# A change to a kernel

A Trainium2 kernel in raw Bass. Each change is traced through the code before it is run; then its result is given, and at the end why.

## The inputs

The reference program's inputs, by name, type and shape:

~~~text
L0_attn_x: float32 [8, 512, 128]
L0_attn_Wq: float32 [128, 128]
L0_attn_bq: float32 [128]
L0_attn_Wk: float32 [128, 128]
L0_attn_bk: float32 [128]
L0_attn_Wv: float32 [128, 128]
L0_attn_bv: float32 [128]
L0_attn_temperature: float32 [16, 1, 1]
L0_ffn_wqkv: float32 [2, 128, 1536]
L0_ffn_q_scale: float32 [2, 64]
L0_ffn_k_scale: float32 [2, 64]
L0_ffn_wo: float32 [2, 512, 128]
L0_ffn_ln_g: float32 [2, 128]
L0_ffn_ln_b: float32 [2, 128]
L0_ffn_w1: float32 [2, 128, 682]
L0_ffn_b1: float32 [2, 682]
L0_ffn_w2: float32 [2, 341, 128]
L0_ffn_b2: float32 [2, 128]
L0_c: float32 [8, 128]
L0_wmod: float32 [128, 768]
~~~

## The kernel

This version passes the check below. Parts that the changes do not touch are left out, as marked.

~~~python
from contextlib import ExitStack
import numpy as np
import concourse.bass as bass
from concourse import mybir
F32 = mybir.dt.float32
F32R = mybir.dt.float32r
BF16 = mybir.dt.bfloat16
ALU = mybir.AluOpType
ACT = mybir.ActivationFunctionType
AX = mybir.AxisListType
P = 128
B, T, D = 8, 512, 128
J = T // P
HA, DA = 16, 8
HQ = 4
L = 2
H, DH, W = 8, 64, 64
INNER = H * DH
PAIRS = H // 2
NW = T // W
HID = (D * 4 * 2) // 3
CH = [P, P, HID - 2 * P]
LN_EPS = 1e-5
NORM_MIN2 = 1e-24
SHIFT2 = 2.0 ** 20
MASKED = -3.0e38
EXP_LN = "natural_log_exp_and_others"
A_BANKS = 3
A_UNITS = [(hh, j, q) for hh in range(HQ) for j in range(J) for q in range(HQ)]
A_ORDER = [("xT", 0), ("xT", 1), "qT", "k", "v"] + A_UNITS
A_USE = {s: i for i, s in enumerate(A_ORDER)}
A_PER = len(A_ORDER) // A_BANKS
B_BANKS = 4
AT_UNITS = [(p, g) for p in range(PAIRS) for g in range(2)]
NU = len(AT_UNITS)
PT_LAG, AV_LAG = 2, 3
PR_SLOTS = 3
def b_order():
    out = [("x2T", 0), ("x2T", 1)]
    for l in range(L):
        for i in range(J):
            out += [("q", l, i), ("k", l, i)]
        for i in range(J):
            out += [("qT", l, i), ("kT", l, i)]
        out += [("v", l, i) for i in range(J)]
        for n in range(NU + AV_LAG):
            for name, lag in (("sim", 0), ("pT", PT_LAG), ("av", AV_LAG)):
                if 0 <= n - lag < NU:
                    out.append((name, l, n - lag))
        out += [("wo", l), ("tok", l), ("lnT", l)]
        for c in range(3):
            out += [("gate", l, c), ("up", l, c)]
        out.append(("w2", l))
    return out + [("yT", 0), ("yT", 1)]
UNITS_AFTER = {("enter",): 3}
for _l in range(L):
    UNITS_AFTER["norm", _l] = 4
    UNITS_AFTER.update({("heads", _l, i): 1 for i in range(J)})
    UNITS_AFTER.update({("v", _l, i): 1 for i in range(J)})
    UNITS_AFTER.update({("att", _l, n): 2 for n in range(7 + _l)})
    UNITS_AFTER["wo", _l] = 0 if _l else 2
    UNITS_AFTER["ln", _l] = 0 if _l else 3
    UNITS_AFTER["down", _l] = 0 if _l else 2
LEAD = 2
LAG = 3
def units_after(*place):
    names = list(UNITS_AFTER)
    if place not in UNITS_AFTER:
        return range(0)
    first = sum(UNITS_AFTER[n] for n in names[:names.index(place)])
    return range(first, first + UNITS_AFTER[place])
assert sum(UNITS_AFTER.values()) == len(A_UNITS)
B_ORDER = b_order()
B_USE = {s: i for i, s in enumerate(B_ORDER)}
assert len(A_ORDER) % A_BANKS == 0 and len(B_ORDER) % B_BANKS == 0
B_PER = len(B_ORDER) // B_BANKS
GROUPS = [(hh, j) for hh in range(HQ) for j in range(J)]
E_RING = 3
X_SLOTS = 3
N_W = 6
N_COLS = 2 + 3 * L + 6 * L + B
LN_CHAIN = 2 + 3
B_CHAIN = (LN_CHAIN + 3) * L
def build(nc, x, wmod, wqkv1, wqkv, wo, w1, w2, cols_in, rows_in_, rotary, out):
    with ExitStack() as ctx:
        def sb(name, shape, dt=F32):
            return ctx.enter_context(nc.sbuf_tensor(name, shape, dt))
        def sem(name):
            return ctx.enter_context(nc.semaphore(name))
        wqkv1_sb = sb("wqkv1_sb", [D, 3, D])
        wq_sb, wk_sb, wv_sb = (wqkv1_sb[:, n, :] for n in range(3))
        wqkv_sb = sb("wqkv_sb", [D, L, 3 * INNER])
        wo_sb = sb("wo_sb", [P, L, PAIRS, D])
        w1_sb = sb("w1_sb", [D, L, 2 * HID])
        w2_sb = sb("w2_sb", [P, L, 3, D])
        cols = sb("cols", [P, N_COLS])
        bq_col, temp_col = cols[:, 0:1], cols[:, 1:2]
        b2_col, lng_col, lnb_col = ([cols[:, 2 + n * L + l:3 + n * L + l] for l in range(L)] for n in range(3))
        b1_col = [[[cols[0:CH[k], n:n + 1] for k in range(3) for n in [2 + 3 * L + (l * 2 + a) * 3 + k]]
                   for a in range(2)] for l in range(L)]
        c_col = cols[:, N_COLS - B:N_COLS]
        rows = sb("rows", [P, 2 * D + 2 * L * DH])
        bk_bc, bv_bc = rows[:, 0:D], rows[:, D:2 * D]
        scale_bc = rows[:, 2 * D:].rearrange("p (w l d) -> p l w d", w=2, l=L)
        rot = sb("rot", [P, L, J, 2, 2, DH])
        gate_bc = sb("gate_bc", [P, 2, B, D])
        mod_col = sb("mod_col", [D, B, 4])
        cT = sb("cT", [D, 3, B])
        ident = sb("ident", [P, P])
        ident_h = sb("ident_h", [P, P], BF16)
        mask = sb("mask", [P, 8 * 2 * W], BF16)
        x_sb = sb("x_sb", [P, X_SLOTS, J, D])
        stats, mv = sb("stats", [P, J, 6]), sb("mv", [P, J, 2])
        stats1, mv1 = sb("stats1", [P, J, 6]), sb("mv1", [P, J, 2])
        var1, logs1, rstd1, tmp1 = (sb(n, [P, J]) for n in ("var1", "logs1", "rstd1", "tmp1"))
        var_e, logs, rstd0, tmp4 = (sb(n, [P, J]) for n in ("var_e", "logs", "rstd0", "tmp4"))
        qT = sb("qT", [D, J, P])
        hi, lo = sb("hi", [P, 2, J, D], F32R), sb("lo", [P, 2, J, D], F32R)
        k_rows = sb("k_rows", [P, HQ, HQ, T], F32R)
        v_rows = sb("v_rows", [P, HQ, T], F32R)
        neg_max = sb("neg_max", [P, len(A_UNITS)])
        z = sb("z", [P, len(A_UNITS)])
        rz = sb("rz", [P, len(A_UNITS)])
        E = sb("E", [P, E_RING, HQ, T])
        kf = E[:, 0, 0:2, :].rearrange("p n (j f) -> p n j f", j=J)
        hT = E[:, 0, 2, :].rearrange("p (j n) -> p j n", j=J)
        xn = E[:, 0, 3, :].rearrange("p (j f) -> p j f", j=J)
        qz = sb("qz", [P, HQ, J, HQ, 32])
        stats2, mv2 = sb("stats2", [P, J, 6]), sb("mv2", [P, J, 2])
        var2, logs2, rstd02, tmp2 = (sb(n, [P, J]) for n in ("var2", "logs2", "rstd02", "tmp2"))
        y = sb("y", [D, T])
        hs = sb("hs", [D, T])
        rot_work = sb("rot_work", [P, 4, INNER])
        xn2 = rot_work[:, 0].rearrange("p (j f) -> p j f", j=J)
        sq, sinp = rot_work[:, 0:2], rot_work[:, 2:4]
        pr = rot_work[:, 0:PR_SLOTS].rearrange("p s (w n) -> p s w n", w=4)
        work = sb("work", [P, 2 * J * INNER])
        qk = work[:, :].rearrange("p (i w n) -> p i w n", i=J, w=2)
        v_al = work[:, 0:J * INNER].rearrange("p (i n) -> p i n", i=J)
# ... lines 140 to 152 left out
        banks = [ctx.enter_context(nc.psum_tensor(f"bank{n}", [P, 512], F32)) for n in range(8)]
        O_BANK = banks[3]
        k_scr = nc.dram_tensor("k_scr", (HQ, HQ, 4, DA, T), F32)
        v_scr = nc.dram_tensor("v_scr", (HQ, HQ, 4, DA, T), F32)
# ... lines 157 to 196 left out
        def a_at(step):
            return A_USE[step] % A_BANKS, A_USE[step] // A_BANKS
        def b_at(step):
            return B_USE[step] % B_BANKS, B_USE[step] // B_BANKS
        credited = a_free + b_free + [rows_in, av_done, parts_out, o_read, stored, ss_ready, rot_sum]
        def passed(eng, s, n):
            eng.wait_ge(s, n + 1)
        def a_take(pe, b, step):
            k, n = a_at(step)
            passed(pe, a_free[k], b * A_PER + n)
            return banks[k], a_full[k]
        def a_see(eng, b, step):
            k, n = a_at(step)
            eng.wait_ge(a_full[k], b * A_PER + n + 1)
            return banks[k], a_free[k]
        def a_done(eng, b, step):
            k, n = a_at(step)
            passed(eng, a_free[k], b * A_PER + n + 1)
        def b_take(pe, b, step, *read):
            k, n = b_at(step)
            need = {k: n}
            for other in read:
                kk, m = b_at(other)
                need[kk] = max(need.get(kk, 0), m + 1)
            for kk, m in need.items():
                passed(pe, b_free[kk], b * B_PER + m)
            return banks[4 + k], b_full[k]
        def b_see(eng, b, step):
            k, n = b_at(step)
            eng.wait_ge(b_full[k], b * B_PER + n + 1)
            return banks[4 + k], b_free[k]
        def b_done(eng, b, *steps):
            need = {}
            for step in steps:
                k, n = b_at(step)
                need[k] = max(need.get(k, 0), n + 1)
            for k, n in need.items():
                passed(eng, b_free[k], b * B_PER + n)
        def stand(eng):
            eng.wait_ge(s_setup, 1)
        def y_done(eng, b, l, half):
            if half:
                b_done(eng, b, ("wo", l))
            elif l:
                b_done(eng, b, ("w2", l - 1))
            else:
                b_done(eng, b, ("x2T", 0), ("x2T", 1))
        block = ctx.enter_context(nc.Block())
        @block.sync
        def _(sp):
            def load(dst, src, s=s_w):
                sp.dma_start(dst, src).then_inc(s, 16)
# ... lines 249 to 260 left out
            def a_load(b):
                sp.dma_start(x_sb[:, b % X_SLOTS], x[b].rearrange("(p j) f -> p j f", j=J)).then_inc(x_loaded, 16)
            def a_parts(b):
                for n, (scr, parts) in enumerate(((k_scr, (hi, hi, lo, lo)), (v_scr, (hi, lo, hi, lo)))):
                    sp.wait_ge(parts_ready, b * 2 + n + 1)
                    for t, part in enumerate(parts):
                        sp.dma_start(scr[:, :, t].rearrange("q h d s -> (q h) d s"),
                                     part[:, n].rearrange("p j f -> p (j f)").bitcast(F32)).then_inc(parts_out, 16)
                passed(sp, parts_out, b * 16 * 8 + 16 * 8)
                for hh in range(HQ):
                    sp.dma_start(k_rows[32 * hh:32 * hh + 32, hh].bitcast(F32),
                                 k_scr[:, hh].rearrange("q t d s -> (t d) q s")).then_inc(rows_in, 16)
                sp.dma_start(v_rows[:].bitcast(F32), v_scr[:].rearrange("q h t d s -> (h t d) q s")).then_inc(rows_in, 16)
            def b_shift_v(b, l):
                b_done(sp, b, ("v", l, J - 1))
                sp.dma_start(v_sh[W:P, :, :], v_al[0:W, :, :]).then_inc(v_shifted, 16)
                sp.dma_start(v_sh[0:W, 1:J, :], v_al[W:P, 0:J - 1, :]).then_inc(v_shifted, 16)
            def b_store(b):
                sp.wait_ge(out_ready, b + 1)
                sp.dma_start(out[b].rearrange("(p j) f -> p j f", j=J), gated).then_inc(stored, 16)
            def batch(b, prep=None):
                if prep is not None:
                    stand(sp)
                    passed(sp, stored, 16 * b)
                    a_load(prep)
                for l in range(L):
                    b_shift_v(b, l)
                if prep is not None:
                    a_parts(prep)
                b_store(b)
            a_load(0)
# ... lines 292 to 301 left out
        def _(pool):
# ... lines 303 to 318 left out
            def b_rotary(b, l, n):
                i, w = divmod(n, 2)
                b_done(pool, b, ("qk"[w], l, i))
                pool.tensor_tensor(qk[:, i, w, :], qk[:, i, w, :], sinp[:, n % 2, :], ALU.add).then_inc(rot_sum, 1)
            def b_probs(b, l, u):
                pool.wait_ge(rz2_ready, (b * L + l) * NU + u + 1)
                pool.tensor_tensor(pr[:, u % PR_SLOTS], pr[:, u % PR_SLOTS],
                                   rz2[:, u, :].unsqueeze(2).broadcast_to([P, 4, 2 * W]),
                                   ALU.mult).then_inc(pr_ready, 1)
            with pool.Fori(0, B) as b:
                for l in range(L):
                    for n in range(2 * J):
                        b_rotary(b, l, n)
                    for u in range(NU):
                        b_probs(b, l, u)
        @block.scalar
        def _(act):
# ... lines 336 to 339 left out
            def a_rsqrt(b):
                act.wait_ge(a_var, b + 1)
                act.activation(logs[:], var_e[:], ACT.Ln).then_inc(a_log, 1)
                act.wait_ge(a_log, b + 1)
                act.activation(rstd0[:], logs[:], ACT.Exp, scale=-0.5).then_inc(a_rstd, 1)
            def a_modulate(b):
                for n in range(2):
                    stand(act)
                    bank, free = a_see(act, b, ("xT", n))
                    act.activation(hT[:, 2 * n:2 * n + 2], bank[:, 0:2 * P].rearrange("p (j n) -> p j n", j=2),
                                   ACT.Identity, scale=mod_col[:, b, 0:1], bias=mod_col[:, b, 1:2]).then_inc(free, 1)
            def a_queries(b):
                bank, free = a_see(act, b, "qT")
                act.activation(qT[:], bank[:].rearrange("p (j n) -> p j n", j=J), ACT.Identity,
                               bias=bq_col).then_inc(free, 1)
            def a_exp(b, n):
                g, q = divmod(n, HQ)
                bank, free = a_see(act, b, A_UNITS[n])
                act.wait_ge(max_ready, b * len(A_UNITS) + n + 1)
                if q == 0:
                    passed(act, av_done, b * len(GROUPS) + max(g - E_RING + 1, 0))
                act.activation(E[:, g % E_RING, q, :], bank[:], ACT.Exp, bias=neg_max[:, n:n + 1],
                               accum_out=z[:, n:n + 1]).then_inc(free, 1)
            def b_rsqrt(b, l):
                act.wait_ge(b_var, b * L + l + 1)
                act.activation(logs2[:], var2[:], ACT.Ln).then_inc(b_log, 1)
                act.wait_ge(b_log, b * L + l + 1)
                act.activation(rstd02[:], logs2[:], ACT.Exp, scale=-0.5).then_inc(b_rstd, 1)
            def b_enter_rsqrt(b):
                act.wait_ge(x2_var, b + 1)
                act.activation(logs1[:], var1[:], ACT.Ln).then_inc(x2_log, 1)
                act.wait_ge(x2_log, b + 1)
                act.activation(rstd1[:], logs1[:], ACT.Exp, scale=-0.5).then_inc(x2_rstd, 1)
            def b_enter(b):
                y_rows = y[:].rearrange("f (p j) -> f j p", j=J)
                for n in range(2):
                    stand(act)
                    bank, free = b_see(act, b, ("x2T", n))
                    act.activation(y_rows[:, 2 * n:2 * n + 2], bank[:, 0:2 * P].rearrange("p (j n) -> p j n", j=2),
                                   ACT.Identity, scale=mod_col[:, b, 2:3],
                                   bias=mod_col[:, b, 3:4]).then_inc(free, 1)
            def b_shift(b, l, half):
                y_done(act, b, l, half)
                act.activation(hs[0:W, :], y[0:W, :], ACT.Copy).then_inc(hs_low, 1)
            def b_square(b, l, n):
                i, w = divmod(n, 2)
                bank, _ = b_see(act, b, ("qk"[w], l, i))
                passed(act, ss_ready, (b * L + l) * 2 * J + max(n - 1, 0))
                act.activation(sq[:, n % 2], bank[:], ACT.Square).then_inc(sq_ready, 1)
            def b_norm(b, l):
                act.wait_ge(ss_all, b * L + l + 1)
                act.activation(nlog[:], ss[:], ACT.Ln).then_inc(ss_log, 1)
                act.wait_ge(ss_log, b * L + l + 1)
                act.activation(rn[:], nlog[:], ACT.Exp, scale=-0.5).then_inc(ss_rsqrt, 1)
            def b_heads(b, l, i):
                bank, _ = b_see(act, b, ("qT", l, i))
                act.activation(q_bd[0:W, :, 2 * i:2 * i + 2, 0, :],
                               bank[:].rearrange("p (c w t) -> p c w t", c=PAIRS, w=2)[0:W],
                               ACT.Copy).then_inc(q_low, 1)
                bank, free = b_see(act, b, ("kT", l, i))
                act.activation(kT[:, :, W + P * i:W + P * i + P], bank[:].rearrange("p (c t) -> p c t", c=PAIRS),
                               ACT.Copy).then_inc(free, 1)
            def b_values(b, l, i):
                bank, free = b_see(act, b, ("v", l, i))
                act.activation(v_al[:, i, :], bank[:], ACT.Copy).then_inc(free, 1)
            def b_exp(b, l, u):
                bank, free = b_see(act, b, ("sim", l, u))
                act.wait_ge(max2, (b * L + l) * NU + u + 1)
                if u >= PR_SLOTS:
                    b_see(act, b, ("pT", l, u - PR_SLOTS))
                for w in range(4):
                    last = act.activation(pr[:, u % PR_SLOTS, w, :], bank[:, 2 * W * w:2 * W * (w + 1)], ACT.Exp,
                                          bias=neg2[:, u, w:w + 1], accum_out=z2[:, u, w:w + 1])
                last.then_inc(free, 1)
            def b_probsT(b, l, u):
                bank, free = b_see(act, b, ("pT", l, u))
                if l == 0 and u == 0:
                    passed(act, stored, 16 * b)
                if u >= 2:
                    b_see(act, b, ("av", l, u - 2))
                act.activation(prT[:, u % 2], bank[:].rearrange("p (w n) -> p w n", w=4), ACT.Copy).then_inc(free, 1)
            def b_ln(b, l):
                bank, free = b_see(act, b, ("lnT", l))
                act.activation(h2T, bank[:], ACT.Identity, scale=lng_col[l], bias=lnb_col[l]).then_inc(free, 1)
            def b_gelu(b, l, k):
                bank, free = b_see(act, b, ("gate", l, k))
                if k == 2:
                    b_done(act, b, ("up", l, 0))
                act.activation(gel[k % 2][0:CH[k]], bank[0:CH[k]], ACT.Gelu,
                               bias=b1_col[l][1][k]).then_inc(free, 1)
            def a_units(b, *place):
                for n in units_after(*place) if b is not None else ():
                    a_exp(b, n)
            def batch(b, nxt=None, prep=None):
                act.preload_act_table_set(EXP_LN)
                b_enter(b)
                a_units(nxt, "enter")
                for l in range(L):
                    b_shift(b, l, 0)
                    for n in range(2 * J):
                        b_square(b, l, n)
                    a_units(nxt, "norm", l)
                    b_norm(b, l)
                    for i in range(J):
                        b_heads(b, l, i)
                        a_units(nxt, "heads", l, i)
                    for i in range(J):
                        b_values(b, l, i)
                        a_units(nxt, "v", l, i)
                    if l == L - 1 and prep is not None:
                        a_rsqrt(prep)
                    for u in range(NU + PT_LAG):
                        if u < NU:
                            b_exp(b, l, u)
                        if u >= PT_LAG:
                            b_probsT(b, l, u - PT_LAG)
                        a_units(nxt, "att", l, u)
                    a_units(nxt, "wo", l)
                    if l == L - 1 and prep is not None:
                        a_modulate(prep)
                    b_shift(b, l, 1)
                    if l == L - 1 and nxt is not None:
                        b_enter_rsqrt(nxt)
                    b_rsqrt(b, l)
                    if l == L - 1 and prep is not None:
                        a_queries(prep)
                    a_units(nxt, "ln", l)
                    b_ln(b, l)
                    for k in range(3):
                        b_gelu(b, l, k)
                    if l < L - 1:
                        act.preload_act_table_set(EXP_LN)
                    a_units(nxt, "down", l)
            act.preload_act_table_set(EXP_LN)
            a_rsqrt(0)
            a_modulate(0)
            a_queries(0)
            for n in range(len(A_UNITS)):
                a_exp(0, n)
            a_rsqrt(1)
            a_modulate(1)
            a_queries(1)
            b_enter_rsqrt(0)
            with act.Fori(0, B - 2) as b:
                batch(b, b + 1, b + 2)
            batch(B - 2, B - 1)
            batch(B - 1)
        @block.vector
        def _(dve):
            def chained(s, per):
                state = [0, 0]
                def start(b):
                    state[:] = [b * per, 0]
                def link(ins):
                    state[1] += 1
                    ins.then_inc(s, 1)
                    dve.wait_ge(s, state[0] + state[1])
                def end():
                    assert state[1] == per, state
                return start, link, end
            s_start, s_link, _ = chained(s_chain, 0)
            ln_start, ln_link, ln_end = chained(ln_chain, LN_CHAIN)
            split_start, split_link, split_end = chained(split_chain, 2)
            a_start, a_link, a_end = chained(a_chain, len(GROUPS))
            enter_start, enter_link, enter_end = chained(enter_chain, LN_CHAIN)
            b_start, b_link, b_end = chained(b_chain, B_CHAIN)
            for s in credited:
                dve.sem_inc(s, 1)
            s_start(0)
            s_link(dve.memset(qz[:], 0.0))
            s_link(dve.memset(q_bd[:], 0.0))
            s_link(dve.memset(kT[:, :, 0:W], 0.0))
            s_link(dve.memset(hs[W:P, 0:1], 0.0))
            dve.wait_ge(s_silexp, 1)
            s_link(dve.tensor_scalar(cT[:, 1, :], cT[:, 1, :], 1.0, None, ALU.add))
            s_link(dve.reciprocal(cT[:, 2, :], cT[:, 1, :]))
            dve.tensor_tensor(cT[:, 1, :], c_col, cT[:, 2, :], ALU.mult).then_inc(s_sil, 1)
            dve.wait_ge(s_mod, 1)
            m = banks[0][:, 0:4 * B].rearrange("p (m b) -> p m b", m=4)
            s_link(dve.tensor_scalar(mod_col[:, :, 0], m[:, 0], 1.0, None, ALU.add))
            s_link(dve.tensor_copy(mod_col[:, :, 1], m[:, 1]))
            s_link(dve.tensor_scalar(mod_col[:, :, 2], m[:, 2], 1.0, None, ALU.add))
            s_link(dve.tensor_copy(mod_col[:, :, 3], m[:, 3]))
            for n in range(4):
                s_link(dve.tensor_copy(gate_bc[:, :, 2 * n:2 * n + 2, :],
                                       banks[1 + n][:].rearrange("p (b g f) -> p g b f", b=2, g=2)))
            raw = gate_bc[:].rearrange("p g b f -> p (g b f)")
            sign, size = (E[:, n].rearrange("p q s -> p (q s)") for n in range(2))
            s_link(dve.tensor_scalar(sign, raw, 0.0, 2.0, ALU.is_ge, ALU.mult))
            s_link(dve.scalar_tensor_tensor(size, raw, -1.0, raw, ALU.mult, ALU.max))
            s_link(dve.tensor_scalar(size, size, 0.25, None, ALU.max))
            s_link(dve.scalar_tensor_tensor(raw, sign, -1.0, size, ALU.add, ALU.mult))
            dve.wait_ge(s_rot, 16 * L)
            dve.wait_ge(s_w, 16 * N_W)
            for l in range(L):
                for w in range(2):
# ... lines 536 to 543 left out
            dve.wait_ge(s_mask_both, 16)
            dve.tensor_scalar(bk_bc, bk_bc, temp_col, None, ALU.mult).then_inc(s_setup, 1)
            dve.wait_ge(s_setup, 1)
            def var_of(src, stats, mv, var, link, ready):
                for j in range(J):
                    last = dve.bn_stats(stats[:, j, :], src[:, j, :])
                link(last)
                dve.tensor_copy(var, ident[:, 0:J])
                for j in range(J):
                    last = dve.bn_aggr(mv[:, j, :], stats[:, j, :])
                link(last)
                dve.tensor_scalar(var, mv[:, :, 1], LN_EPS, None, ALU.add).then_inc(ready, 1)
            def newton(v, r, t, link):
                link(dve.scalar_tensor_tensor(t, v, -0.5, r, ALU.mult, ALU.mult))
                link(dve.tensor_tensor(t, t, r, ALU.mult))
                link(dve.scalar_tensor_tensor(r, t, 1.5, r, ALU.add, ALU.mult))
            def normalize(dst, src, mv, rstd):
                for j in range(J):
                    last = dve.tensor_scalar(dst[:, j, :], src[:, j, :], mv[:, j, 0:1], rstd[:, j:j + 1],
                                             ALU.subtract, ALU.mult)
                return last
            def a_var_of(b):
                ln_start(b)
                stand(dve)
                dve.wait_ge(x_loaded, 16 * b + 16)
                var_of(x_sb[:, b % X_SLOTS], stats, mv, var_e[:], ln_link, a_var)
            def a_normalize(b):
                dve.wait_ge(a_rstd, b + 1)
                newton(var_e[:], rstd0[:], tmp4[:], ln_link)
                normalize(xn, x_sb[:, b % X_SLOTS], mv, rstd0).then_inc(xn_ready, 1)
                ln_end()
            def a_split(b):
                split_start(b)
                for n, step in enumerate("kv"):
                    bank, free = a_see(dve, b, step)
                    src = bank[:].rearrange("p (j f) -> p j f", j=J)
                    if n == 0:
                        passed(dve, parts_out, b * 16 * 8)
                        dve.scalar_tensor_tensor(kf[:, n], src, temp_col,
                                                 bk_bc.unsqueeze(1).broadcast_to([P, J, D]),
                                                 ALU.mult, ALU.add).then_inc(free, 1)
                    else:
                        dve.tensor_tensor(kf[:, n], src, bv_bc.unsqueeze(1).broadcast_to([P, J, D]),
                                          ALU.add).then_inc(free, 1)
                    a_done(dve, b, step)
                    split_link(dve.tensor_copy(hi[:, n], kf[:, n]))
                    dve.tensor_tensor(lo[:, n], kf[:, n], hi[:, n].bitcast(F32), ALU.subtract).then_inc(parts_ready, 1)
                split_end()
            def a_max(b, n):
                bank, _ = a_see(dve, b, A_UNITS[n])
                dve.tensor_reduce(neg_max[:, n:n + 1], bank[:], AX.X, ALU.max, negate=True).then_inc(max_ready, 1)
            def a_weigh(b, g):
                hh, j = GROUPS[g]
                a_done(dve, b, A_UNITS[HQ * g + HQ - 1])
                a_link(dve.reciprocal(rz[:, HQ * g:HQ * g + HQ], z[:, HQ * g:HQ * g + HQ]))
                if g == 0:
                    a_done(dve, b, "qT")
                dve.tensor_tensor(qz[:, hh, j, :, DA * hh:DA * hh + DA],
                                  qT[:, j, :].rearrange("p (q h d) -> p q h d", q=HQ, h=HQ)[:, :, hh, :],
                                  rz[:, HQ * g:HQ * g + HQ].unsqueeze(2).broadcast_to([P, HQ, DA]),
                                  ALU.mult).then_inc(qz_ready, 1)
            def a_residual(b):
                passed(dve, av_done, b * len(GROUPS) + len(GROUPS))
                dve.tensor_tensor(xn, O_BANK[:].rearrange("p (j f) -> p j f", j=J),
                                  gate_bc[:, 0, b, :].unsqueeze(1).broadcast_to([P, J, D]),
                                  ALU.mult).then_inc(o_read, 1)
                passed(dve, o_read, b + 1)
                xb = x_sb[:, b % X_SLOTS]
                dve.tensor_tensor(xb, xb, xn, ALU.add).then_inc(x2_ready, 1)
                a_end()
            def b_enter_var(b):
                enter_start(b)
                stand(dve)
                dve.wait_ge(x2_ready, b + 1)
                var_of(x_sb[:, b % X_SLOTS], stats1, mv1, var1[:], enter_link, x2_var)
            def b_enter_normalize(b):
                dve.wait_ge(x2_rstd, b + 1)
                newton(var1[:], rstd1[:], tmp1[:], enter_link)
                normalize(xn2, x_sb[:, b % X_SLOTS], mv1, rstd1).then_inc(xn2_ready, 1)
                enter_end()
            def b_shift(b, l, half):
                y_done(dve, b, l, half)
                dve.tensor_copy(hs[W:P, 1:T], y[W:P, 0:T - 1]).then_inc(hs_up, 1)
# ... lines 627 to 641 left out
            def b_norm(b, l):
                passed(dve, ss_ready, (b * L + l + 1) * 2 * J)
                dve.tensor_scalar(ss[:], ss[:], NORM_MIN2, SHIFT2, ALU.max, ALU.mult).then_inc(ss_all, 1)
                dve.wait_ge(ss_rsqrt, b * L + l + 1)
                newton(ss[:], rn[:], nt[:], b_link)
                for i in range(J):
                    passed(dve, rot_sum, (b * L + l) * 2 * J + 2 * i + 2)
                    v = qk[:, i].rearrange("p w (h d) -> p (w h) d", h=H)
                    dve.tensor_tensor(v, v, rn[:, i].rearrange("p w h -> p (w h)").unsqueeze(2)
                                      .broadcast_to([P, 2 * H, DH]), ALU.mult).then_inc(qk_ready, 1)
            def b_heads(b, l, i):
                bank, free = b_see(dve, b, ("qT", l, i))
                dve.wait_ge(q_low, (b * L + l) * J + i + 1)
                dve.tensor_copy(q_bd[W:P, :, 2 * i:2 * i + 2, 1, :],
                                bank[:].rearrange("p (c w t) -> p c w t", c=PAIRS, w=2)[W:P]).then_inc(free, 1)
            def b_pad_v(b, l):
                b_see(dve, b, ("v", l, 0))
                dve.memset(v_sh[0:W, 0, :], 0.0).then_inc(v_pad, 1)
            def b_max(b, l, u):
                bank, _ = b_see(dve, b, ("sim", l, u))
                dve.tensor_reduce(neg2[:, u, :], bank[:].rearrange("p (w n) -> p w n", w=4), AX.X, ALU.max,
                                  negate=True).then_inc(max2, 1)
            def b_sums(b, l, u):
                b_done(dve, b, ("sim", l, u))
                dve.reciprocal(rz2[:, u, :], z2[:, u, :]).then_inc(rz2_ready, 1)
            def b_heads_out(b, l, u):
                p, g = AT_UNITS[u]
                bank, free = b_see(dve, b, ("av", l, u))
                src = bank[:].rearrange("p (w h t) -> p w h t", w=4, h=2)
                dst = oT[:, p, 4 * W * g:4 * W * (g + 1)].rearrange("p (w t) -> p w t", w=4)
                dve.tensor_copy(dst[0:W], src[0:W, :, 0, :])
                dve.tensor_copy(dst[W:P], src[W:P, :, 1, :]).then_inc(free, 1)
            def b_residual(b, l):
                bank, free = b_see(dve, b, ("wo", l))
                y_read(dve, b, l, 0)
                dve.tensor_tensor(y[:], bank[:], y[:], ALU.add).then_inc(free, 1)
            def y_read(dve, b, l, half):
                dve.wait_ge(hs_low, (b * L + l) * 2 + half + 1)
                dve.wait_ge(hs_up, (b * L + l) * 2 + half + 1)
            def b_ln_var(b, l):
                stand(dve)
                bank, _ = b_see(dve, b, ("tok", l))
                var_of(bank[:].rearrange("p (j f) -> p j f", j=J), stats2, mv2, var2[:], b_link, b_var)
            def b_ln(b, l):
                bank, free = b_see(dve, b, ("tok", l))
                src = bank[:].rearrange("p (j f) -> p j f", j=J)
                dve.wait_ge(b_rstd, b * L + l + 1)
                newton(var2[:], rstd02[:], tmp2[:], b_link)
                normalize(hn, src, mv2, rstd02).then_inc(free, 1)
            def b_up(b, l, k):
                bank, free = b_see(dve, b, ("up", l, k))
                b_done(dve, b, ("gate", l, k))
                dve.scalar_tensor_tensor(up[k][0:CH[k]], bank[0:CH[k]], b1_col[l][0][k],
                                         gel[k % 2][0:CH[k]], ALU.add, ALU.mult).then_inc(free, 1)
            def b_down(b, l):
                bank, free = b_see(dve, b, ("w2", l))
                y_read(dve, b, l, 1)
                dve.scalar_tensor_tensor(y[:], bank[:], b2_col[l], y[:], ALU.add, ALU.add).then_inc(free, 1)
            def b_out(b):
                for n in range(2):
                    bank, free = b_see(dve, b, ("yT", n))
                    dve.tensor_tensor(gated[:, 2 * n:2 * n + 2], bank[:, 0:2 * P].rearrange("p (j f) -> p j f", j=2),
                                      gate_bc[:, 1, b, :].unsqueeze(1).broadcast_to([P, 2, D]),
                                      ALU.mult).then_inc(free, 1)
                b_done(dve, b, ("yT", 0), ("yT", 1))
                dve.tensor_tensor(gated, gated, x_sb[:, b % X_SLOTS], ALU.add).then_inc(out_ready, 1)
                b_end()
            def a_unit(b, n):
                if n == 0:
                    a_start(b)
                if n < len(A_UNITS):
                    a_max(b, n)
                if n >= HQ - 1 + LAG - 1 and (n - (HQ - 1 + LAG - 1)) % HQ == 0:
                    a_weigh(b, (n - (HQ - 1 + LAG - 1)) // HQ)
            def a_units(b, *place):
                for n in units_after(*place) if b is not None else ():
                    a_unit(b, n)
            def a_finish(b):
                for n in range(len(A_UNITS), len(A_UNITS) + LAG):
                    a_unit(b, n)
                a_residual(b)
            def batch(b, nxt=None, prep=None):
                a_units(nxt, "enter")
                b_start(b)
                for l in range(L):
                    b_shift(b, l, 0)
                    for n in range(2 * J):
                        b_rotate(b, l, n)
                    a_units(nxt, "norm", l)
                    b_norm(b, l)
                    for i in range(J):
                        b_heads(b, l, i)
                        a_units(nxt, "heads", l, i)
                    b_pad_v(b, l)
                    for i in range(J):
                        a_units(nxt, "v", l, i)
                    if l == L - 1 and prep is not None:
                        a_var_of(prep)
                    for u in range(NU + AV_LAG):
                        if u < NU:
                            b_max(b, l, u)
                        if 1 <= u <= NU:
                            b_sums(b, l, u - 1)
                        if u >= AV_LAG:
                            b_heads_out(b, l, u - AV_LAG)
                        a_units(nxt, "att", l, u)
                        if l == L - 1 and u == NU and nxt is not None:
                            a_finish(nxt)
                            b_enter_var(nxt)
                            if prep is not None:
                                a_normalize(prep)
                    a_units(nxt, "wo", l)
                    b_residual(b, l)
                    b_shift(b, l, 1)
                    if l == L - 1 and nxt is not None:
                        b_enter_normalize(nxt)
                    b_ln_var(b, l)
                    a_units(nxt, "ln", l)
                    b_ln(b, l)
                    if l == L - 1 and prep is not None:
                        a_split(prep)
                    for k in range(3):
                        b_up(b, l, k)
                    a_units(nxt, "down", l)
                    b_down(b, l)
                b_out(b)
            a_var_of(0)
            a_normalize(0)
            a_split(0)
            for n in range(len(A_UNITS)):
                a_unit(0, n)
            a_var_of(1)
            a_finish(0)
            a_normalize(1)
            b_enter_var(0)
            a_split(1)
            b_enter_normalize(0)
            with dve.Fori(0, B - 2) as b:
                batch(b, b + 1, b + 2)
            batch(B - 2, B - 1)
            batch(B - 1)
        @block.tensor
        def _(pe):
            pe.wait_ge(s_c, 32)
            pe.wait_ge(s_sil, 1)
            sil = cT[:, 1, :]
            for n, m in enumerate((1, 0, 4, 3)):
                pe.matmul(banks[0][:, B * n:B * (n + 1)], wmod_sb[:, D * m:D * (m + 1)], sil, start=True, stop=True)
            for b in range(B):
                for n, m in enumerate((2, 5)):
                    o = (b % 2) * 2 * D + n * D
                    last = pe.matmul(banks[1 + b // 2][:, o:o + D], sil[:, b:b + 1].broadcast_to([D, P]),
                                     wmod_sb[:, D * m:D * (m + 1)], start=True, stop=True)
            last.then_inc(s_mod, 1)
            pe.wait_ge(s_setup, 1)
            pe.wait_ge(s_w, 16 * N_W)
            pe.wait_ge(s_ident, 2)
            def a_transpose(b):
                pe.wait_ge(xn_ready, b + 1)
                for n in range(2):
                    bank, full = a_take(pe, b, ("xT", n))
                    for j in range(2):
                        last = pe.transpose(bank[:, P * j:P * (j + 1)], xn[:, 2 * n + j, :], ident[:])
                    last.then_inc(full, 1)
            def a_project(b):
                for n in range(2):
                    a_done(pe, b, ("xT", n))
                bank, full = a_take(pe, b, "qT")
                pe.matmul(bank[:], wq_sb, E[:, 0, 2, :], start=True, stop=True).then_inc(full, 1)
                for step, w in (("k", wk_sb), ("v", wv_sb)):
                    bank, full = a_take(pe, b, step)
                    for j in range(J):
                        last = pe.matmul(bank[:, D * j:D * (j + 1)], hT[:, j, :], w, start=True, stop=True)
                    last.then_inc(full, 1)
            def a_scores(b, n):
                hh, j, q = A_UNITS[n]
                if n == 0:
                    passed(pe, rows_in, (b + 1) * 16 * (HQ + 1))
                bank, full = a_take(pe, b, A_UNITS[n])
                pe.matmul(bank[:], k_rows[:, hh, q, P * j:P * (j + 1)], v_rows[:, q, :],
                          start=True, stop=True).then_inc(full, 1)
            def a_values(b, g):
                hh, j = GROUPS[g]
                pe.wait_ge(qz_ready, b * len(GROUPS) + g + 1)
                if g == 0:
                    passed(pe, o_read, b)
                for q in range(HQ):
                    last = pe.matmul(O_BANK[32 * q:32 * q + 32, :], qz[:, hh, j, q, :], E[:, g % E_RING, q, :],
                                     start=(g == 0), stop=(g == len(GROUPS) - 1))
                last.then_inc(av_done, 1)
            def b_enter(b):
                pe.wait_ge(xn2_ready, b + 1)
                for n in range(2):
                    bank, full = b_take(pe, b, ("x2T", n))
                    for j in range(2):
                        last = pe.transpose(bank[:, P * j:P * (j + 1)], xn2[:, 2 * n + j, :], ident[:])
                    last.then_inc(full, 1)
            def hs_wait(b, l, half):
                pe.wait_ge(hs_low, (b * L + l) * 2 + half + 1)
                pe.wait_ge(hs_up, (b * L + l) * 2 + half + 1)
            def b_project(b, l, i, w):
                bank, full = b_take(pe, b, ("qkv"[w], l, i))
                pe.matmul(bank[:], hs[:, P * i:P * (i + 1)], wqkv_sb[:, l, INNER * w:INNER * (w + 1)],
                          start=True, stop=True).then_inc(full, 1)
            def b_heads(b, l, i):
                pe.wait_ge(qk_ready, (b * L + l) * J + i + 1)
                for w in range(2):
                    bank, full = b_take(pe, b, (("qT", "kT")[w], l, i))
                    for p in range(PAIRS):
                        last = pe.transpose(bank[:, P * p:P * (p + 1)], qk[:, i, w, P * p:P * (p + 1)], ident[:])
                    last.then_inc(full, 1)
            def b_scores(b, l, u):
                p, g = AT_UNITS[u]
                tiles = [(s, l, 2 * g + i) for s in ("qT", "kT") for i in range(2)] if u < 2 else []
                bank, full = b_take(pe, b, ("sim", l, u), *tiles)
                pe.matmul(bank[:], ident_h[:], mask[:, (1 if g else 0) * 512:(2 if g else 1) * 512],
                          start=True, stop=False)
                for w in range(4):
                    n = 4 * g + w
                    last = pe.matmul(bank[:, 2 * W * w:2 * W * (w + 1)], q_bd[:, p, n].rearrange("p h t -> p (h t)"),
                                     kT[:, p, W * n:W * n + 2 * W], start=False, stop=(w == 3))
                last.then_inc(full, 1)
            def b_probsT(b, l, u):
                pe.wait_ge(pr_ready, (b * L + l) * NU + u + 1)
                bank, full = b_take(pe, b, ("pT", l, u))
                for w in range(4):
                    last = pe.transpose(bank[:, P * w:P * (w + 1)], pr[:, u % PR_SLOTS, w, :], ident[:])
                last.then_inc(full, 1)
            def b_values(b, l, u):
                p, g = AT_UNITS[u]
                if u == 0:
                    pe.wait_ge(v_shifted, (b * L + l + 1) * 32)
                    pe.wait_ge(v_pad, b * L + l + 1)
                tiles = [("v", l, i) for i in range(J)] if u == 0 else []
                bank, full = b_take(pe, b, ("av", l, u), ("pT", l, u), *tiles)
                for w in range(4):
                    n = 4 * g + w
                    v = v_al[:, n // 2] if n % 2 else v_sh[:, n // 2]
                    last = pe.matmul(bank[:, P * w:P * (w + 1)], v[:, P * p:P * (p + 1)], prT[:, u % 2, w, :],
                                     start=True, stop=True)
                last.then_inc(full, 1)
            def b_project_out(b, l):
                bank, full = b_take(pe, b, ("wo", l), *(("av", l, u) for u in range(NU)))
                for p in range(PAIRS):
                    last = pe.matmul(bank[:], wo_sb[:, l, p, :], oT[:, p, :], start=(p == 0), stop=(p == PAIRS - 1))
                last.then_inc(full, 1)
            def b_ln_in(b, l):
                hs_wait(b, l, 1)
                bank, full = b_take(pe, b, ("tok", l))
                for i in range(J):
                    last = pe.transpose(bank[:, P * i:P * (i + 1)], hs[:, P * i:P * (i + 1)], ident[:])
                last.then_inc(full, 1)
            def b_ln_out(b, l):
                bank, full = b_take(pe, b, ("lnT", l), ("tok", l))
                for i in range(J):
                    last = pe.transpose(bank[:, P * i:P * (i + 1)], hn[:, i, :], ident[:])
                last.then_inc(full, 1)
            def b_hidden(b, l, k, a):
                bank, full = b_take(pe, b, (("up", "gate")[a], l, k), ("lnT", l))
                o = a * HID + P * k
                pe.matmul(bank[0:CH[k]], w1_sb[:, l, o:o + CH[k]], h2T, start=True, stop=True).then_inc(full, 1)
            def b_down(b, l):
                bank, full = b_take(pe, b, ("w2", l), *(("up", l, k) for k in range(3)))
                for k in range(3):
                    last = pe.matmul(bank[:], w2_sb[0:CH[k], l, k, :], up[k][0:CH[k]], start=(k == 0), stop=(k == 2))
                last.then_inc(full, 1)
            def b_leave(b):
                y_rows = y[:].rearrange("f (p j) -> f j p", j=J)
                for n in range(2):
                    bank, full = b_take(pe, b, ("yT", n), ("w2", L - 1))
                    for j in range(2):
                        last = pe.transpose(bank[:, P * j:P * (j + 1)], y_rows[:, 2 * n + j, :], ident[:])
                    last.then_inc(full, 1)
            def a_unit(b, n):
                if n + LEAD < len(A_UNITS):
                    a_scores(b, n + LEAD)
                if n >= HQ - 1 + LAG and (n - (HQ - 1 + LAG)) % HQ == 0:
                    a_values(b, (n - (HQ - 1 + LAG)) // HQ)
            def a_units(b, *place):
                for n in units_after(*place) if b is not None else ():
                    if n == 0:
                        a_begin(b)
                    a_unit(b, n)
            def a_begin(b):
                for n in range(LEAD):
                    a_scores(b, n)
            def a_finish(b):
                for n in range(len(A_UNITS), len(A_UNITS) + LAG):
                    a_unit(b, n)
            def batch(b, nxt=None, prep=None):
                b_enter(b)
                a_units(nxt, "enter")
                for l in range(L):
                    hs_wait(b, l, 0)
                    for i in range(J):
                        for w in range(2):
                            b_project(b, l, i, w)
                    a_units(nxt, "norm", l)
                    for i in range(J):
                        b_heads(b, l, i)
                        a_units(nxt, "heads", l, i)
                    for i in range(J):
                        b_project(b, l, i, 2)
                        a_units(nxt, "v", l, i)
                    for u in range(NU + AV_LAG):
                        if u < NU:
                            b_scores(b, l, u)
                        if PT_LAG <= u < NU + PT_LAG:
                            b_probsT(b, l, u - PT_LAG)
                        if u >= AV_LAG:
                            b_values(b, l, u - AV_LAG)
                        a_units(nxt, "att", l, u)
                        if l == L - 1 and u == NU and nxt is not None:
                            a_finish(nxt)
                    b_project_out(b, l)
                    a_units(nxt, "wo", l)
                    if l == L - 1 and prep is not None:
                        a_transpose(prep)
                    b_ln_in(b, l)
                    if l == L - 1 and prep is not None:
                        a_project(prep)
                    a_units(nxt, "ln", l)
                    b_ln_out(b, l)
                    for k in range(3):
                        b_hidden(b, l, k, 1)
                        b_hidden(b, l, k, 0)
                    a_units(nxt, "down", l)
                    b_down(b, l)
                b_leave(b)
            a_transpose(0)
            a_project(0)
            a_begin(0)
            for n in range(len(A_UNITS)):
                a_unit(0, n)
            a_finish(0)
            a_transpose(1)
            a_project(1)
            with pe.Fori(0, B - 2) as b:
                batch(b, b + 1, b + 2)
            batch(B - 2, B - 1)
            batch(B - 1)
def laid_out(inputs):
    a = {n[3:]: np.asarray(v) for n, v in inputs.items()}
    cols = np.zeros((P, N_COLS), np.float32)
    cols[:, 0] = a["attn_bq"]
    cols[:, 1] = np.repeat(a["attn_temperature"].reshape(-1), DA)
    for l in range(L):
        cols[:, 2 + l] = a["ffn_b2"][l]
        cols[:, 2 + L + l] = a["ffn_ln_g"][l]
        cols[:, 2 + 2 * L + l] = a["ffn_ln_b"][l]
        for h in range(2):
            for k in range(3):
                cols[:CH[k], 2 + 3 * L + (l * 2 + h) * 3 + k] = a["ffn_b1"][l, h * HID + P * k:][:CH[k]]
    cols[:, N_COLS - B:] = a["c"].T
    w2 = np.zeros((L, 3 * P, D), np.float32)
    w2[:, :HID] = a["ffn_w2"]
    return {
        "x": a["attn_x"], "wmod": a["wmod"],
        "wqkv1": np.stack([a["attn_Wq"], a["attn_Wk"], a["attn_Wv"]], 1),
        "wqkv": a["ffn_wqkv"].transpose(1, 0, 2),
        "wo": a["ffn_wo"].reshape(L, PAIRS, P, D).transpose(2, 0, 1, 3),
        "w1": a["ffn_w1"].transpose(1, 0, 2),
        "w2": w2.reshape(L, 3, P, D).transpose(2, 0, 1, 3),
        "cols": cols,
        "rows": np.concatenate([a["attn_bk"], a["attn_bv"], a["ffn_q_scale"].reshape(-1), a["ffn_k_scale"].reshape(-1)]),
        "rotary": rotary_tables(),
    }
def rotary_tables():
    half = np.arange(0, DH, 2, dtype=np.float32)
    inv = (np.float32(1.0) / np.float32(10000.0) ** (half / np.float32(DH))).astype(np.float32)
    t = np.arange(T, dtype=np.float32)
    freqs = t[:, None] * inv[None, :]
    freqs = np.concatenate([freqs, freqs], -1).astype(np.float64)
    base = (half + np.float32(0.4 * DH)) / np.float32(1.4 * DH)
    power = (t - T // 2) / np.float32(W // 2)
    scale = base[None, :].astype(np.float32) ** power[:, None]
    scale = np.concatenate([scale, scale], -1).astype(np.float64)
    sign = np.where(np.arange(DH) < DH // 2, -1.0, 1.0)
    cos, sin = np.cos(freqs), np.sin(freqs) * sign
    q = np.stack([cos * scale, sin * scale], 1) * 8.0 * 1024.0
    k = np.stack([cos / scale, sin / scale], 1) * 1024.0
    tab = np.stack([q, k], 1).astype(np.float32)
    return np.ascontiguousarray(tab.reshape(J, P, 2, 2, DH).transpose(1, 0, 2, 3, 4))
def kernel(**inputs):
    import concourse.bacc as _bacc
    from concourse.bass_utils import run_bass_kernel_spmd as _run
    nc = _bacc.Bacc("TRN2", target_bir_lowering=False, num_devices=1)
    arrays, args = {}, []
    for name, a in laid_out(inputs).items():
        a = np.ascontiguousarray(a)
        arrays[f"in_{name}"] = a
        args.append(nc.dram_tensor(f"in_{name}", a.shape, mybir.dt.from_np(a.dtype), kind="ExternalInput").ap())
    out = nc.dram_tensor("out", (B, T, D), F32, kind="ExternalOutput").ap()
# ... lines 1035 to 1038 left out
~~~

## The check

Each version is built for the chip and then run in the instruction-level simulator with its race detector on. The run must end, and the outputs must be finite and agree with the reference within bounds. A version can fail by a data race, a semaphore race, a deadlock, NaN or inf, wrong values, a read of memory that it has not written, or a refusal by the build. The simulator fills memory that was never written with NaN and refuses most reads of bytes that still belong to an earlier tile.

## Change 1, to the kernel above

~~~diff
--- before.py
+++ after.py
@@ -57,7 +57,7 @@
     UNITS_AFTER["norm", _l] = 4
     UNITS_AFTER.update({("heads", _l, i): 1 for i in range(J)})
     UNITS_AFTER.update({("v", _l, i): 1 for i in range(J)})
-    UNITS_AFTER.update({("att", _l, n): 2 for n in range(7 + _l)})
+    UNITS_AFTER.update({(s, _l, n): 1 for n in range(7 + _l) for s in ("scores", "values")})
     UNITS_AFTER["wo", _l] = 0 if _l else 2
     UNITS_AFTER["ln", _l] = 0 if _l else 3
     UNITS_AFTER["down", _l] = 0 if _l else 2
@@ -451,13 +451,14 @@
                     for u in range(NU + PT_LAG):
                         if u < NU:
                             b_exp(b, l, u)
+                        a_units(nxt, "scores", l, u)
                         if u >= PT_LAG:
                             b_probsT(b, l, u - PT_LAG)
-                        a_units(nxt, "att", l, u)
+                        a_units(nxt, "values", l, u)
                     a_units(nxt, "wo", l)
+                    b_shift(b, l, 1)
                     if l == L - 1 and prep is not None:
                         a_modulate(prep)
-                    b_shift(b, l, 1)
                     if l == L - 1 and nxt is not None:
                         b_enter_rsqrt(nxt)
                     b_rsqrt(b, l)
@@ -740,22 +741,24 @@
                     for u in range(NU + AV_LAG):
                         if u < NU:
                             b_max(b, l, u)
+                        a_units(nxt, "scores", l, u)
                         if 1 <= u <= NU:
                             b_sums(b, l, u - 1)
                         if u >= AV_LAG:
                             b_heads_out(b, l, u - AV_LAG)
-                        a_units(nxt, "att", l, u)
-                        if l == L - 1 and u == NU and nxt is not None:
-                            a_finish(nxt)
-                            b_enter_var(nxt)
-                            if prep is not None:
-                                a_normalize(prep)
+                        a_units(nxt, "values", l, u)
+                    if l == L - 1 and nxt is not None:
+                        a_finish(nxt)
+                        if prep is not None:
+                            a_normalize(prep)
                     a_units(nxt, "wo", l)
                     b_residual(b, l)
                     b_shift(b, l, 1)
                     if l == L - 1 and nxt is not None:
+                        b_enter_var(nxt)
+                    b_ln_var(b, l)
+                    if l == L - 1 and nxt is not None:
                         b_enter_normalize(nxt)
-                    b_ln_var(b, l)
                     a_units(nxt, "ln", l)
                     b_ln(b, l)
                     if l == L - 1 and prep is not None:
@@ -946,11 +949,12 @@
                     for u in range(NU + AV_LAG):
                         if u < NU:
                             b_scores(b, l, u)
+                        a_units(nxt, "scores", l, u)
                         if PT_LAG <= u < NU + PT_LAG:
                             b_probsT(b, l, u - PT_LAG)
                         if u >= AV_LAG:
                             b_values(b, l, u - AV_LAG)
-                        a_units(nxt, "att", l, u)
+                        a_units(nxt, "values", l, u)
                         if l == L - 1 and u == NU and nxt is not None:
                             a_finish(nxt)
                     b_project_out(b, l)
~~~

### Trace

1. Hunks in order.
- `UNITS_AFTER`: key ("att", l, n) with count 2 becomes ("scores", l, n) and ("values", l, n), count 1 each, n in range(7 + l).
- ACT attention loop: one `a_units` goes between `b_exp` and `b_probsT`, one after. Touches A banks 0 to 2, E, z, neg_max, `a_free`.
- ACT tail: `b_shift(b, l, 1)` moves ahead of `a_modulate(prep)`. Touches hs, y, hT, `hs_low`.
- DVE attention loop: units split the same way. `a_finish(nxt)` and `a_normalize(prep)` move from iteration u == NU to after the loop. Touches rz, qz, xn, O_BANK, x_sb, `qz_ready`, `o_read`.
- DVE tail: `b_enter_var(nxt)` goes after `b_shift(b, l, 1)`, and `b_enter_normalize(nxt)` after `b_ln_var`. Touches stats1, var1, xn2, `x2_var`, `xn2_ready`.
- PE attention loop: units split. `a_finish(nxt)` stays under `u == NU`.

2. Does the count assert still hold? Old sum: 3 + (4+4+4+14+2+3+2) + (4+4+4+16) = 3 + 33 + 28 = 64. New att part: 7 × 2 × 1 = 14 and 8 × 2 × 1 = 16. The total is 64 = len(A_UNITS). The comprehension has `for n` outside and `for s` inside, so the keys run scores 0, values 0, scores 1, and so on, which is the call order on all three engines. For l = 1 the names run to n = 7, and every loop reaches u = 7. A missing key gives `range(0)`. This closes.

3. Which units fall where for l = 1? Before the l = 1 attention: 3 + 33 + 12 = 48. So u = 0 takes units 48 and 49, u = 3 takes 54 and 55, and u = 7 takes 62 and 63. At u = 8 no ordinary unit remains.

4. Can the split inside one iteration block? Take u = 3, l = 1.
- PE: sim 3, unit 54, pT 1, av 0, unit 55.
- ACT: exp 3, unit 54, probsT 1, unit 55.
- DVE: max 3, unit 54, sums 2, heads_out 0, unit 55.
Unit 54 on PE issues a_scores(56), which needs the bank freed by the use three earlier, a_exp(53), placed at u = 2 on ACT. It also issues a_values(12), since 54 - 6 = 48, and that waits for qz_ready of group 12, given by DVE unit 53 at u = 2. ACT unit 54 waits for max 54, which DVE issues after `b_max(3)` and before `b_sums(2)`. DVE unit 53 weighs group 12 and waits for exp 51. Everything looks backward or level.

5. B banks under the split: sim(u) reuses the bank four uses back, av(u-5), freed by heads_out at iteration u-2. pT(u-2) reuses sim(u-1), freed by ACT exp(u-1). av(u-3) reuses pT(u-3), freed by ACT probsT(u-3) at iteration u-1. pT(u-2) also needs `pr_ready`, which comes from the pool after DVE b_sums(u-2) at iteration u-1. None of these depends on a unit of the same iteration that sits later. The interleaving closes for the ordinary units.

6. The moved finish: what does PE need at u == NU? NU = 8. PE at u = 8, l = 1 issues `b_probsT(6)` and `b_values(5)`, then `a_finish(nxt)` runs n = 64, 65, 66. The test `n >= HQ - 1 + LAG` is n >= 6, and (66 - 6) % 4 == 0, so n = 66 calls a_values(15). Its first line is `pe.wait_ge(qz_ready, b * len(GROUPS) + g + 1)`. In the first loop trip b = 0 and nxt = 1, so the wait is for 16 + 15 + 1 = 32.

7. Who makes qz_ready 32? Only `a_weigh(b, g)` increments it. DVE `a_unit` weighs when n >= 5 and (n - 5) % 4 == 0. Batch 0 gave 16 before the loop. For nxt = 1, units up to 63 give n = 5, 9, ..., 61, so g = 0 to 14, bringing the value to 31. Group 15 comes at n = 65, which exists only in DVE `a_finish`, range(64, 67). The 32nd increment therefore sits behind the new position of `a_finish(nxt)`.

8. What does DVE need before it gets there? The call now follows the whole loop `for u in range(NU + AV_LAG)`, u = 0 to 10.
- u = 8: `b_sums(7)` and `b_heads_out(5)`. PE issued b_values(5) at u = 8 ahead of its a_finish, so this passes.
- u = 9: `b_heads_out(b, l, 6)`, whose first line is `b_see(dve, b, ("av", l, 6))`, a wait on b_full. The increment is `last.then_inc(full, 1)` in PE b_values(6).
- PE runs b_values(6) at u = 9, after its a_finish of u = 8.

9. Can PE get past the wait some other way? The matmul of a_values(15) is behind an explicit `wait_ge` in the PE stream. The Trainium skill's TensorE page says only LDWEIGHTS is pulled ahead and matmuls stay in program order; b_values(6) also stands after that wait in PE's own instruction stream. On DVE the wait for av 6 likewise stands in front of the group-15 reciprocal and multiply.

10. Can the wait for av 6 be met by another count? Semaphore value per bank is b * B_PER + n + 1, and PE is the only incrementer of b_full in the printed lines, in use order. After a_finish the pending B steps on PE are pT 7 and av 6 onward. The threshold is reached only by av 6 itself. So the cycle is closed: PE at qz_ready >= 32 needs DVE `a_weigh(15)`; DVE at av 6 needs PE b_values(6). ACT meanwhile stops in b_probsT(7), whose pT 7 is also PE work of u = 9. The pool has nothing that increments either semaphore.

11. Was this cycle absent before? Formerly DVE ran a_finish(nxt) inside u == NU, right after heads_out(5), so group 15 was weighed before the wait for av 6. The old position gave qz_ready 32 with only exp 63 pending. The difference comes solely from the move.

12. Remaining places, briefly. ACT `b_shift(b, l, 1)` before `a_modulate`: y_done waits for ("wo", l), and PE issues project_out before a_transpose, so the order agrees. DVE a_normalize writes xn, a slice of E slot 0, after a_residual has waited for all 16 av_done, so the last E reads of nxt are finished. `b_enter_var` after b_shift still precedes `b_enter_normalize`, and ACT's x2_rstd lies between; ACT's `b_rsqrt` waits for b_var after `b_enter_rsqrt`, and DVE `b_ln_var` is not blocked by x2_rstd. xn2 writes rot_work later than before. These lie past the stop of step 10.

13. Could a race be reported earlier? Up to iteration 8 of l = 1 only the unit interleaving changed, and the semaphores guarding banks, E, pr and prT are the same with absolute counts (steps 4 and 5). b_rotate is left out, but the change does not touch it.

14. Weighing: the cycle between PE `a_finish` at u = 8 and DVE `b_heads_out` at u = 9 holds on every schedule in the first looped batch. Nothing found precedes it. The forecast is a hang.

Verdict before the run: it deadlocks (chance of passing: 2 in 100).

### Result

The version deadlocked.

~~~text
DeadlockException: Deadlock detected!
simulate(): machine quiescent with 27 timeline(s) still parked — deadlock:
  core 0 I-142: parked on SemWait { wait: SyncWait { sync_type: semaphore, id: 127, ant_name: Some("parts_ready"), wait_mode: sem_ge_reg, wait_value: None, wait_reg: Some("SP_tmp_139") }, receive_overhead_ns: 0 }
  core 0 I-1433: parked on SemWait { wait: SyncWait { sync_type: semaphore, id: 136, ant_name: Some("b_full1"), wait_mode: sem_ge_reg, wait_value: None, wait_reg: Some("Activation_tmp_1430") }, receive_overhead_ns: 4 }
  core 0 I-223: parked on SemWait { wait: SyncWait { sync_type: semaphore, id: 141, ant_name: Some("b_free2"), wait_mode: sem_ge_reg, wait_value: None, wait_reg: Some("Pool_tmp_220") }, receive_overhead_ns: 35 }
  core 0 I-3476: parked on SemWait { wait: SyncWait { sync_type: semaphore, id: 137, ant_name: Some("b_full2"), wait_mode: sem_ge_reg, wait_value: None, wait_reg: Some("DVE_tmp_3468") }, receive_overhead_ns: 7 }
  core 0 I-5849: parked on SemWait { wait: SyncWait { sync_type: semaphore, id: 131, ant_name: Some("qz_ready"), wait_mode: sem_ge_reg, wait_value: None, wait_reg: Some("PE_tmp_5846") }, receive_overhead_ns: 29 }
[cut]
~~~

## Trying a fix

Step 10 found this cycle. PE's `qz_ready` wait is a_values(15); DVE's `b_full2` wait is av 6, use 98; the Activation wait on `b_full1` is pT 7, use 97. PE's `a_finish(nxt)` must follow its attention loop, matching the moved DVE call.

~~~diff
--- before.py
+++ after.py
@@ -956,6 +956,6 @@
                             b_values(b, l, u - AV_LAG)
                         a_units(nxt, "values", l, u)
-                        if l == L - 1 and u == NU and nxt is not None:
-                            a_finish(nxt)
+                    if l == L - 1 and nxt is not None:
+                        a_finish(nxt)
                     b_project_out(b, l)
                     a_units(nxt, "wo", l)
~~~

PE now issues av 6 and av 7 before waiting for group 15, so DVE can leave its loop and weigh it. The last `av_done` still precedes `a_residual` and `a_transpose(prep)`. The prologue already runs `a_finish(0)`, `a_normalize(1)`, `b_enter_var(0)` in the new DVE order. The remaining risk is the moved tail, where `b_enter_normalize` writes xn2 later, and buffers defined in left-out lines; its printed waits close, so a pass is likely. Chance of passing: 90 in 100.

The patched version passed the check.

The run confirms that moving PE's `a_finish(nxt)` behind its attention loop cures the cycle; the patched version was not run on a chip. The patch gives up issuing a_values(15) before pT 7, av 6 and av 7. "must follow its attention loop" is too strong: weighing group 15 inside DVE's loop, ahead of its wait for av 6, would also break the ring. The moved tail passed with the rest, but no run tested it alone. The printed code shows no other place to mend.

## Why change 1 failed

The rule comes from the code: each engine obeys its waits in stream order, so a wait must not stand before work that its own increment depends on. Before the change both `a_finish(nxt)` calls stood under `u == NU`, so group 15 was weighed before DVE's next wait for an av tile. A chip would hang too, since the same semaphore waits are in its instruction streams (not run).

The trace in hindsight. The forecast was right. Steps 6 to 8 decided it, and what they say of the waits and counts holds. Steps 6 and 8 each call a wait the first line of its function, but a line that unpacks `GROUPS[g]` or `AT_UNITS[u]` stands before it; the order of the waits is the same. Step 5 is false as a general rule: its three reuse pairs all hold only for u = 5 to 7 (at u = 3, for example, sim 3 takes the bank of sim 0, pT 1 that of sim 1 and av 0 that of sim 2), but the cycle does not rest on it. The result settles step 10: the three engines are parked at the places the trace gave. It also bears out step 13, as no race was reported first. Step 12's reordered tail lies past the stop, so the failing run does not test it; the patched version keeps that tail and passes. `b_rotate` is left out, and the cycle does not rest on it. The trace named no second fault, and none showed after the repair.

To carry over. When a change moves a call that gives an increment to a later place in one engine's stream, such as a finish call out of a software-pipelined loop, find the engine that waits for that increment. For each wait that now stands before the moved call, check that the work which fulfils it does not stand, directly or through another engine, behind that engine's wait.
